# A change to a kernel

A Trainium2 kernel in Tile for eight cores. Each change is traced through the code before it is run; then its result is given, and at the end why.

## The inputs

From the reference program:

~~~python
kernel_name = 'mk_hybrid_d1_jaxref_r8_0cd0e3'
~~~

The reference program's inputs, by name, type and shape, before any split over the cores:

~~~text
L0_attn_a_x: bfloat16 [4, 512, 128]
L0_attn_a_proj_w: bfloat16 [2, 128, 512]
L0_attn_a_proj_b: bfloat16 [2, 512]
L0_attn_a_reto_w: bfloat16 [2, 128, 128]
L0_attn_a_reto_b: bfloat16 [2, 128]
L0_attn_a_ln1_g: bfloat16 [2, 128]
L0_attn_a_ln1_b: bfloat16 [2, 128]
L0_attn_a_ln2_g: bfloat16 [2, 128]
L0_attn_a_ln2_b: bfloat16 [2, 128]
L0_attn_a_ffn1_w: bfloat16 [2, 128, 512]
L0_attn_a_ffn1_b: bfloat16 [2, 512]
L0_attn_a_ffn2_w: bfloat16 [2, 512, 128]
L0_attn_a_ffn2_b: bfloat16 [2, 128]
L0_attn_a_lnf_g: bfloat16 [128]
L0_attn_a_lnf_b: bfloat16 [128]
L0_attn_b_Wq: bfloat16 [16, 128, 8]
L0_attn_b_Wk: bfloat16 [16, 128, 8]
L0_attn_b_Wv: bfloat16 [16, 128, 8]
L0_attn_b_Wo: bfloat16 [128, 128]
L0_attn_b_bo: bfloat16 [128]
L0_ffn_gate_w: bfloat16 [128, 8]
L0_ffn_w1: bfloat16 [8, 128, 512]
L0_ffn_w3: bfloat16 [8, 128, 512]
L0_ffn_w2: bfloat16 [8, 512, 128]
~~~

## The kernel

This version passes the check below.

~~~python
import numpy as np
import ml_dtypes
from concourse import mybir
import concourse.bass as bass
AF = mybir.ActivationFunctionType
ALU = mybir.AluOpType
AX = mybir.AxisListType
F32 = mybir.dt.float32
BF = mybir.dt.bfloat16
HF = mybir.dt.float16
NEG = -1e30
EPS = 1e-5
def input_shard_spec():
    return {"L0_attn_a_x": (("core_a", "core_b"), None, None)}
def _tables():
    gamma = np.float32(1.0) - np.float32(2.0) ** (-5.0 - np.arange(16, dtype=np.float32))
    g = np.repeat(gamma.astype(np.float64), 8)
    hd = np.arange(128)
    r = np.arange(128)
    var = ((hd[:, None] % 32) // 8 == np.arange(4)[None, :]).astype(np.float64)
    block = (hd[:, None] // 8 == hd[None, :] // 8).astype(np.float64)
    ident = np.eye(128)
    tri = (r[None, :] >= r[:, None]).astype(np.float64)
    onesexp = np.broadcast_to((np.arange(32)[None, :] // 8 == np.arange(4)[:, None]).astype(np.float64).reshape(1, 128), (128, 128))
    wvmask = np.broadcast_to(var.T.reshape(1, 512), (128, 512))
    cb = np.concatenate([ident, tri, block, onesexp, wvmask], axis=1)
    pb, pf = [], []
    for half in (0, 1):
        oA, pA, oB, pB = half, 1 - half, 3 - half, 2 + half
        fA, fB = float(half == 1), float(half == 0)
        pos = lambda c: c * 128 + r
        tq = np.stack([g[:, None] ** pos(c)[None, :] for c in (oA, oB)], 1).reshape(128, 256)
        tk = np.stack([g[:, None] ** -pos(c)[None, :].astype(float) for c in (oA, oB)], 1).reshape(128, 1, 256)
        tk = (tk * var[:, :, None]).reshape(128, 1024)
        tkn = np.stack([s * g[None, :] ** -pos(c)[:, None].astype(float) for c, s in ((oA, 1), (pA, 1), (oB, 1), (pB, fB))], 1).reshape(128, 512)
        sc = np.stack([np.full(128, fA), np.full(128, fB)], 1)
        aug = np.zeros((128, 5))
        aug[9::32, 0] = -60000.0
        aug[10::32, 1] = -60000.0
        aug[8::32, 2:5] = 1.0
        aug[9::32, 3] = 60000.0 * (half == 0)
        aug[10::32, 4] = 60000.0 * (half == 1)
        pf.append(np.concatenate([tq, tk, tkn, aug, sc], axis=1))
        causal_n = np.where(r[None, :] <= r[:, None], 0.0, NEG)
        causal_t = causal_n.T
        pb.append(np.concatenate([causal_n, causal_t, block * fA], axis=1))
    return (cb.astype(ml_dtypes.bfloat16), np.stack(pb).astype(ml_dtypes.bfloat16), np.stack(pf).astype(np.float32))
def kernel(tc, ins, outs):
    nc = tc.nc
    V, S, T, G, SP = nc.vector, nc.scalar, nc.tensor, nc.gpsimd, nc.sync
    out = outs[0]
    I = {k.replace("L0_attn_a_", "a_").replace("L0_attn_b_", "b_").replace("L0_ffn_", "f_"): v for k, v in ins.items()}
    cb_np, pb_np, pf_np = _tables()
    cb_d, pb_d, pf_d = nc.inline_tensor(cb_np, "cb"), nc.inline_tensor(pb_np, "pb"), nc.inline_tensor(pf_np, "pf")
    pid = nc.partition_id()
    half = pid % 2
    peer = (pid // 2) * 2 + (1 - half)
    groups = [list(range(8))]
    with (
        tc.sbuf_pool(name="const", bufs=1) as cp,
        tc.sbuf_pool(name="work", bufs=2) as wp,
        tc.psum_pool(name="pbig", bufs=3) as pbig,
        tc.psum_pool(name="psm", bufs=2) as psm,
    ):
        def big():
            return pbig.tile([128, 1024], F32, name="big", tag="big")
        def small():
            return psm.tile([128, 512], F32, name="sm", tag="sm")
        def smallb():
            return psm.tile([128, 512], BF, name="smb", tag="sm")
        def smallh():
            return psm.tile([128, 512], HF, name="smh", tag="sm")
        def load(shape, dt, src, name, eng=SP):
            t = cp.tile(shape, dt, name=name)
            eng.dma_start(out=t[:], in_=src)
            return t
        x0 = cp.tile([128, 4, 128], BF, name="x0")
        xd = I["a_x"][0]
        for s, off in enumerate((half, 1 - half, 3 - half, half + 2)):
            SP.dma_start(out=x0[:, s, :], in_=xd[bass.ds(off * 128, 128), :])
        cb = load(list(cb_np.shape), BF, cb_d[:, :], "cbt", S)
        vec = cp.tile([16, 128], BF, name="vec")
        for k, nm in enumerate(("a_ln1_g", "a_ln1_b", "a_ln2_g", "a_ln2_b")):
            S.dma_start(out=vec[2 * k:2 * k + 2, :], in_=I[nm][:, :])
        S.dma_start(out=vec[8:16, :], in_=I["a_proj_b"][:, :].rearrange("l (c d) -> (l c) d", c=4))
        pw = load([128, 2, 512], BF, I["a_proj_w"][:, :, :].rearrange("l d f -> d l f"), "pw")
        pf = load([128, pf_np.shape[2]], F32, pf_d[bass.ds(half, 1), :, :].rearrange("o p f -> p (o f)"), "pft")
        pb = load([128, pb_np.shape[2]], BF, pb_d[bass.ds(half, 1), :, :].rearrange("o p f -> p (o f)"), "pbt")
        brow = {}
        for nm, w in (("a_proj_b", 512), ("a_reto_b", 128), ("a_ffn1_b", 512), ("a_ffn2_b", 128)):
            t = cp.tile([1, 2, w], BF, name=nm + "row")
            SP.dma_start(out=t[:], in_=I[nm][:, :].unsqueeze(0))
            brow[nm] = t
        rw = load([128, 2, 128], BF, I["a_reto_w"][:, :, :].rearrange("l d f -> d l f"), "rw")
        f1 = load([128, 2, 512], BF, I["a_ffn1_w"][:, :, :].rearrange("l d f -> d l f"), "f1")
        f2 = load([128, 2, 4, 128], BF, I["a_ffn2_w"][:, :, :].rearrange("l (p c) d -> p l c d", c=4), "f2")
        lnf = cp.tile([128, 2, 128], BF, name="lnf")
        SP.dma_start(out=lnf[:, 0, :], in_=I["a_lnf_g"][:].unsqueeze(0).broadcast_to([128, 128]))
        SP.dma_start(out=lnf[:, 1, :], in_=I["a_lnf_b"][:].unsqueeze(0).broadcast_to([128, 128]))
        gwb = load([128, 8], BF, I["f_gate_w"][:, :], "gwb")
        w1 = load([128, 8, 512], BF, I["f_w1"][:, :, :].rearrange("e d f -> d e f"), "w1")
        w3 = load([128, 8, 512], BF, I["f_w3"][:, :, :].rearrange("e d f -> d e f"), "w3")
        w2 = load([128, 8, 4, 128], BF, I["f_w2"][:, :, :].rearrange("e (p c) d -> p e c d", c=4), "w2")
        wqkv = cp.tile([128, 3, 16, 8], BF, name="wqkv")
        for k, nm in enumerate(("b_Wq", "b_Wk", "b_Wv")):
            SP.dma_start(out=wqkv[:, k, :, :], in_=I[nm][:, :, :].rearrange("h d k -> d h k"))
        wo = load([128, 128], BF, I["b_Wo"][:, :], "wo")
        bo = load([1, 128], BF, I["b_bo"][:].unsqueeze(0), "bo")
        identb, tri, block = cb[:, 0:128], cb[:, 128:256], cb[:, 256:384]
        idh = cp.tile([128, 128], HF, name="idh")
        V.tensor_copy(idh[:], identb)
        ident = idh[:]
        onesexp = cb[:, 384:512].rearrange("p (i c) -> p i c", i=4)
        wvmask = cb[:, 512:1024].rearrange("p (i c) -> p i c", i=4)
        tq = pf[:, 0:256]
        tk = pf[:, 256:1280].rearrange("p (i n) -> p i n", i=4)
        tkn = pf[:, 1280:1792].rearrange("p (s c) -> p s c", s=4)
        aug = lambda c: pf[:, 1792 + c:1793 + c]
        fA, fB = pf[:, 1797:1798], pf[:, 1798:1799]
        mN, mT = pb[:, 0:128], pb[:, 128:256]
        blockA = pb[:, 256:384]
        ones = cp.tile([1, 512], BF, name="ones")
        V.memset(ones[:], 1.0)
        vt = smallb()
        T.transpose(vt[:, 0:16], vec[:], identb[0:16, 0:16])
        vT = cp.tile([128, 16], F32, name="vT")
        V.tensor_copy(vT[:], vt[:, 0:16])
        hb = cp.tile([128, 2], F32, name="hb")
        V.tensor_scalar(hb[:], vT[:, 8:16].rearrange("p (l c) -> p l c", l=2)[:, :, 3], 0.5, None, ALU.mult)
        wvx = cp.tile([128, 3, 4, 128], BF, name="wvx")
        bvx = cp.tile([1, 2, 4, 128], BF, name="bvx")
        for l in range(2):
            V.tensor_tensor(wvx[:, l], pw[:, l, 256:384].unsqueeze(1).broadcast_to([128, 4, 128]), wvmask, ALU.mult)
            V.tensor_tensor(bvx[:, l], brow["a_proj_b"][:, l, 256:384].unsqueeze(1).broadcast_to([1, 4, 128]), wvmask[0:1], ALU.mult)
        mhalf = cp.tile([128, 4], F32, name="mhalf")
        V.memset(mhalf[:], -0.5)
        def rsqrt(o, v, n):
            ve = wp.tile([128, n], F32, name="ve%d" % n, tag="ve")
            V.tensor_scalar(ve[:], v, EPS, None, ALU.add)
            G.tensor_tensor(o, ve[:], mhalf[:, 0:n], ALU.pow)
        def ln_stats(x, n, tag):
            st = wp.tile([128, n, 6], F32, name="st" + tag, tag="st")
            mv = wp.tile([128, n, 2], F32, name="mv" + tag, tag="mv")
            for t in range(n):
                V.bn_stats(st[:, t, :], x[:, t, :])
            for t in range(n):
                V.bn_aggr(mv[:, t, :], st[:, t, :])
            rs = wp.tile([128, n], F32, name="rs" + tag, tag="rs")
            rsqrt(rs[:], mv[:, :, 1], n)
            return mv, rs
        def normalize(x, mv, rs, n, dt, tag):
            xh = wp.tile([128, n, 128], dt, name="xh" + tag, tag="xh" + str(dt))
            for t in range(n):
                V.tensor_scalar(xh[:, t, :], x[:, t, :], mv[:, t, 0:1], rs[:, t:t + 1], ALU.subtract, ALU.mult)
            return xh
        mv, rs = ln_stats(x0, 4, "0")
        xr = cp.tile([128, 2, 128], F32, name="xr")
        for t in range(2):
            V.tensor_scalar(xr[:, t, :], x0[:, 2 * t, :], mv[:, 2 * t, 0:1], rs[:, 2 * t:2 * t + 1], ALU.subtract, ALU.mult)
        vr = wp.tile([128, 4], F32, name="vr")
        V.tensor_tensor(vr[:], mv[:, :, 1], rs[:], ALU.mult)
        V.tensor_tensor(vr[:], vr[:], rs[:], ALU.mult)
        rsqrt(vr[:], vr[:], 4)
        V.tensor_tensor(vr[:], vr[:], rs[:], ALU.mult)
        xh = normalize(x0, mv, vr, 4, HF, "l0")
        ubuf = cp.tile([128, 2, 128], BF, name="ubuf")
        uall = cp.tile([128, 8, 256], BF, name="uall")
        for l in range(2):
            nt = 4 if l == 0 else 2
            if l == 1:
                mv, rs = ln_stats(xr, 2, "a1")
                xh = normalize(xr, mv, rs, 2, HF, "a1")
            pt = smallh()
            for t in range(nt):
                T.transpose(pt[:, t * 128:(t + 1) * 128], xh[:, t, :], ident)
            xT = wp.tile([128, nt, 128], HF, name="xT%d" % l)
            V.tensor_scalar(xT[:], pt[:, 0:nt * 128].rearrange("p (t n) -> p t n", t=nt), vT[:, l:l + 1], vT[:, 2 + l:3 + l], ALU.mult, ALU.add)
            own = [0, 2] if l == 0 else [0, 1]
            xo_ap = xT[:, 0::2, :] if l == 0 else xT[:]
            pbias = lambda c: vT[:, 8 + 4 * l + c:9 + 4 * l + c]
            qk = big()
            T.matmul(qk[:, 0:256], lhsT=pw[:, l, 0:128], rhs=xo_ap, start=True, stop=True)
            T.matmul(qk[:, 512:768], lhsT=pw[:, l, 128:256], rhs=xo_ap, start=True, stop=True)
            T.matmul(qk[:, 256:512], lhsT=pw[:, l, 384:512], rhs=xo_ap, start=True, stop=True)
            qT = wp.tile([128, 256], BF, name="qT")
            V.scalar_tensor_tensor(qT[:], qk[:, 0:256], pbias(0), tq, ALU.add, ALU.mult)
            kx = wp.tile([128, 4, 256], BF, name="kx")
            V.scalar_tensor_tensor(kx[:], qk[:, 512:768].unsqueeze(1).broadcast_to([128, 4, 256]), pbias(1), tk, ALU.add, ALU.mult)
            xob = wp.tile([128, 256], HF, name="xob")
            S.activation(xob[:], qk[:, 256:512], AF.Identity, bias=pbias(3))
            th = wp.tile([128, 256], HF, name="th")
            S.activation(th[:], qk[:, 256:512], AF.Tanh, bias=hb[:, l:l + 1], scale=0.5)
            gt = wp.tile([128, 256], HF, name="gt")
            V.scalar_tensor_tensor(gt[:], th[:], 1.0, xob[:], ALU.add, ALU.mult)
            kn = wp.tile([128, nt, 128], BF, name="kn%d" % l)
            vn = wp.tile([128, nt, 128], HF, name="vn%d" % l)
            for t in range(nt):
                if l == 0 and t == 2:
                    continue
                pk = small()
                T.matmul(pk[:, 0:256], lhsT=xT[:, t, :], rhs=pw[:, l, 128:384], start=True, stop=False)
                T.matmul(pk[:, 0:256], lhsT=ones[:, 0:128], rhs=brow["a_proj_b"][:, l, 128:384], start=False, stop=True)
                slot = t if l == 0 else 2 * t
                V.tensor_tensor(kn[:, t, :], pk[:, 0:128], tkn[:, slot, :], ALU.mult)
                S.copy(vn[:, t, :], pk[:, 128:256])
            vx = wp.tile([128, 2, 4, 128], HF, name="vx")
            for t in range(2):
                pv = small()
                T.matmul(pv[:], lhsT=xT[:, own[t], :], rhs=wvx[:, l], start=True, stop=False)
                T.matmul(pv[:], lhsT=ones[:, 0:128], rhs=bvx[:, l], start=False, stop=True)
                S.copy(vx[:, t], pv[:].rearrange("p (i c) -> p i c", i=4))
            sA = wp.tile([128, 128], BF, name="sA")
            sB = wp.tile([128, 128], BF, name="sB")
            if l == 0:
                pu = small()
                T.matmul(pu[:, 0:128], lhsT=kn[:, 1, :], rhs=vn[:, 1, :], start=True, stop=True)
                T.matmul(pu[:, 128:256], lhsT=kn[:, 0, :], rhs=vn[:, 0, :], start=True, stop=False)
                T.matmul(pu[:, 128:256], lhsT=kn[:, 1, :], rhs=vn[:, 1, :], start=False, stop=False)
                T.matmul(pu[:, 128:256], lhsT=kn[:, 3, :], rhs=vn[:, 3, :], start=False, stop=True)
                V.tensor_tensor(sA[:], pu[:, 0:128], blockA, ALU.mult)
                V.tensor_tensor(sB[:], pu[:, 128:256], block, ALU.mult)
            else:
                pu = small()
                for t in range(2):
                    T.matmul(pu[:, t * 128:(t + 1) * 128], lhsT=kn[:, t, :], rhs=vn[:, t, :], start=True, stop=True)
                V.tensor_tensor(ubuf[:], pu[:, 0:256].rearrange("p (t c) -> p t c", t=2), block.unsqueeze(1).broadcast_to([128, 2, 128]), ALU.mult)
                with tc.collective(replica_groups=groups, shared_outs=[uall[:]], sems=1, stream="u") as cc:
                    (recv,) = cc.sems
                    n = cc.remote_dma_broadcast_einops(uall[:], ubuf[:].rearrange("p t c -> p (t c)"), remote_sem=recv, repeat="R p f -> S p R f")
                    cc.wait_inc(recv, n, acquire=[uall[:]])
            scT = wp.tile([128, 2, 4, 4, 128], HF, name="scT")
            for t in range(2):
                for jp in range(2):
                    ps = big()
                    for i in range(4):
                        for jj in range(2):
                            j = 2 * jp + jj
                            T.matmul(ps[:, jj * 512 + i * 128: jj * 512 + (i + 1) * 128], lhsT=kx[32 * j:32 * j + 32, i, t * 128:(t + 1) * 128], rhs=qT[32 * j:32 * j + 32, t * 128:(t + 1) * 128], start=True, stop=True)
                    V.tensor_tensor(scT[:, t, 2 * jp:2 * jp + 2].rearrange("p j i n -> p (j i) n"), ps[:].rearrange("p (a n) -> p a n", n=128), tri.unsqueeze(1).broadcast_to([128, 8, 128]), ALU.mult)
            ret = small()
            for t in range(2):
                for i in range(4):
                    for j in range(4):
                        T.matmul(ret[32 * j:32 * j + 32, t * 128:(t + 1) * 128], lhsT=vx[:, t, i, 32 * j:32 * j + 32], rhs=scT[:, t, j, i, :], start=(t == 0 and i == 0), stop=False, skip_group_check=True, tile_position=(0, 32 * j))
            if l == 1:
                rB = wp.tile([128, 256], BF, name="rB")
                V.tensor_copy(rB[:], uall[:, bass.ds(peer, 1), :].rearrange("p o f -> p (o f)"))
                V.tensor_scalar(sA[:], rB[:, 0:128], fA, None, ALU.mult)
                V.tensor_tensor(sB[:], rB[:, 0:128], ubuf[:, 0, :], ALU.add)
                V.scalar_tensor_tensor(sB[:], rB[:, 128:256], fB, sB[:], ALU.mult, ALU.add)
            T.matmul(ret[:, 0:128], lhsT=sA[:], rhs=qT[:, 0:128], start=False, stop=True, skip_group_check=True)
            T.matmul(ret[:, 128:256], lhsT=sB[:], rhs=qT[:, 128:256], start=False, stop=True, skip_group_check=True)
            gd = wp.tile([128, 256], HF, name="gd")
            V.scalar_tensor_tensor(gd[:], ret[:, 0:256], 0.5, gt[:], ALU.mult, ALU.mult)
            po = small()
            for t in range(2):
                T.matmul(po[:, t * 128:(t + 1) * 128], lhsT=gd[:, t * 128:(t + 1) * 128], rhs=rw[:, l, :], start=True, stop=False)
                T.matmul(po[:, t * 128:(t + 1) * 128], lhsT=ones[:, 0:128], rhs=brow["a_reto_b"][:, l, :], start=False, stop=True)
            V.tensor_tensor(xr[:], po[:, 0:256].rearrange("p (t c) -> p t c", t=2), xr[:], ALU.add)
            mv, rs = ln_stats(xr, 2, "f%d" % l)
            xh2 = normalize(xr, mv, rs, 2, HF, "f%d" % l)
            pt = smallh()
            for t in range(2):
                T.transpose(pt[:, t * 128:(t + 1) * 128], xh2[:, t, :], ident)
            xT2 = wp.tile([128, 256], HF, name="xT2")
            V.tensor_scalar(xT2[:], pt[:, 0:256], vT[:, 4 + l:5 + l], vT[:, 6 + l:7 + l], ALU.mult, ALU.add)
            hh = wp.tile([128, 4, 256], HF, name="hh")
            f1v = f1[:, l, :].rearrange("p (q c) -> p c q", c=4)
            b1v = brow["a_ffn1_b"][:, l, :].rearrange("p (q c) -> p c q", c=4)
            ph = big()
            for c in range(4):
                T.matmul(ph[:, c * 256:(c + 1) * 256], lhsT=f1v[:, c, :], rhs=xT2[:], start=True, stop=False)
                T.matmul(ph[:, c * 256:(c + 1) * 256], lhsT=b1v[:, c, :], rhs=ones[:, 0:256], start=False, stop=True)
                if c % 2 == 1:
                    S.activation(hh[:, c - 1:c + 1, :], ph[:, (c - 1) * 256:(c + 1) * 256].rearrange("p (c n) -> p c n", c=2), AF.Gelu)
            pf2 = small()
            for t in range(2):
                for c in range(4):
                    T.matmul(pf2[:, t * 128:(t + 1) * 128], lhsT=hh[:, c, t * 128:(t + 1) * 128], rhs=f2[:, l, c, :], start=(c == 0), stop=False)
                T.matmul(pf2[:, t * 128:(t + 1) * 128], lhsT=ones[:, 0:128], rhs=brow["a_ffn2_b"][:, l, :], start=False, stop=True)
            V.tensor_tensor(xr[:], pf2[:, 0:256].rearrange("p (t c) -> p t c", t=2), xr[:], ALU.add)
        mv, rs = ln_stats(xr, 2, "lf")
        xhf = normalize(xr, mv, rs, 2, F32, "lf")
        x1 = cp.tile([128, 2, 128], F32, name="x1")
        V.tensor_tensor(xhf[:], xhf[:], lnf[:, 0:1, :].broadcast_to([128, 2, 128]), ALU.mult)
        V.tensor_tensor(xhf[:], xhf[:], lnf[:, 1:2, :].broadcast_to([128, 2, 128]), ALU.add)
        V.tensor_tensor(x1[:], xhf[:], x0[:, 0::2, :], ALU.add)
        def moe(x, odt, nm):
            mv, rs = ln_stats(x, 2, nm)
            xh = normalize(x, mv, rs, 2, HF, nm)
            pt = smallh()
            for t in range(2):
                T.transpose(pt[:, t * 128:(t + 1) * 128], xh[:, t, :], ident)
            xT = wp.tile([128, 256], HF, name="xTm")
            V.tensor_copy(xT[:], pt[:, 0:256])
            pl = small()
            for t in range(2):
                T.matmul(pl[:, t * 8:(t + 1) * 8], lhsT=xT[:, t * 128:(t + 1) * 128], rhs=gwb[:], start=True, stop=True)
            lg = wp.tile([128, 2, 8], F32, name="lg")
            V.tensor_copy(lg[:], pl[:, 0:16].rearrange("p (t e) -> p t e", t=2))
            mx = wp.tile([128, 2, 8], F32, name="mx")
            for t in range(2):
                V.max(out=mx[:, t, :], in_=lg[:, t, :])
            sm = wp.tile([128, 2], F32, name="smid")
            V.tensor_tensor(sm[:], mx[:, :, 0], mx[:, :, 1], ALU.add)
            df = wp.tile([128, 2, 8], F32, name="df")
            for t in range(2):
                V.tensor_scalar(df[:, t, :], lg[:, t, :], 2.0, sm[:, t:t + 1], ALU.mult, ALU.subtract)
            tg = wp.tile([128, 2, 8], F32, name="tg")
            S.activation(tg[:], df[:], AF.Tanh, scale=0.5)
            ge = wp.tile([128, 2, 8], F32, name="ge")
            for t in range(2):
                V.tensor_scalar(ge[:, t, :], lg[:, t, :], mx[:, t, 1:2], None, ALU.is_ge)
            gate = wp.tile([128, 2, 8], HF, name="gate")
            V.scalar_tensor_tensor(gate[:].rearrange("p t e -> p (t e)"), tg[:].rearrange("p t e -> p (t e)"), 1.0, ge[:].rearrange("p t e -> p (t e)"), ALU.add, ALU.mult)
            xg = wp.tile([128, 8, 256], HF, name="xg")
            acc = small()
            def gates(q):
                pg = big()
                for e4 in range(4):
                    e = 4 * q + e4
                    for t in range(2):
                        T.matmul(pg[:, e4 * 256 + t * 128: e4 * 256 + (t + 1) * 128], lhsT=gate[:, t, e:e + 1].broadcast_to([128, 128]), rhs=ident, start=True, stop=True)
                V.tensor_tensor(xg[:, 4 * q:4 * q + 4, :], pg[:].rearrange("p (e n) -> p e n", e=4), xT[:].unsqueeze(1).broadcast_to([128, 4, 256]), ALU.mult)
            def up(e, w, rhs):
                p = big()
                wv = w[:, e, :].rearrange("p (q c) -> p c q", c=4)
                for c in range(4):
                    T.matmul(p[:, c * 256:(c + 1) * 256], lhsT=wv[:, c, :], rhs=rhs, start=True, stop=True)
                return p
            sil = wp.tile([128, 8, 1024], HF, name="sil", bufs=1)
            hs = wp.tile([128, 8, 4, 256], HF, name="hs", bufs=1)
            def silu(e):
                a = up(e, w1, xT[:])
                S.activation(sil[:, e, :], a[:], AF.Silu)
            def down(e):
                for t in range(2):
                    for c in range(4):
                        T.matmul(acc[:, t * 128:(t + 1) * 128], lhsT=hs[:, e, c, t * 128:(t + 1) * 128], rhs=w2[:, e, c, :], start=(e == 0 and t == 0 and c == 0), stop=(e == 7 and c == 3), skip_group_check=True)
            silu(0)
            silu(1)
            gates(0)
            gates(1)
            for e in range(8):
                b = up(e, w3, xg[:, e, :])
                V.tensor_tensor(hs[:, e].rearrange("p c n -> p (c n)"), b[:], sil[:, e, :], ALU.mult)
                if e + 2 < 8:
                    silu(e + 2)
                if e > 0:
                    down(e - 1)
            down(7)
            xo = cp.tile([128, 2, 128], odt, name="xo" + nm)
            V.scalar_tensor_tensor(xo[:].rearrange("p t c -> p (t c)"), acc[:, 0:256], 0.5, x[:].rearrange("p t c -> p (t c)"), ALU.mult, ALU.add)
            return xo
        x2 = moe(x1, F32, "m0")
        V.tensor_tensor(wvx[:, 2], wqkv[:, 2].rearrange("p h k -> p (h k)").unsqueeze(1).broadcast_to([128, 4, 128]), wvmask, ALU.mult)
        wx = cp.tile([128, 2, 4, 128], BF, name="wx")
        G.memset(wx[:], 0.0)
        for k in range(2):
            for i in range(4):
                G.tensor_copy(wx[:, k, i].rearrange("p (j c) -> p j c", j=4)[:, :, 0:8], wqkv[:, k].rearrange("p (j i) d -> p i j d", i=4)[:, i])
        pwo = smallb()
        T.transpose(pwo[:, 0:128], wo[:], identb)
        woT = cp.tile([128, 128], BF, name="woT")
        V.tensor_copy(woT[:], pwo[:, 0:128])
        mv, rs = ln_stats(x2, 2, "at")
        xh = normalize(x2, mv, rs, 2, HF, "at")
        pt = smallh()
        for t in range(2):
            T.transpose(pt[:, t * 128:(t + 1) * 128], xh[:, t, :], ident)
        xTo = cp.tile([128, 2, 128], HF, name="xTo")
        V.tensor_copy(xTo[:], pt[:, 0:256].rearrange("p (t n) -> p t n", t=2))
        xall = cp.tile([128, 8, 256], HF, name="xall")
        with tc.collective(replica_groups=groups, shared_outs=[xall[:]], sems=1, stream="x") as cc:
            (recv,) = cc.sems
            n = cc.remote_dma_broadcast_einops(xall[:], xTo[:].rearrange("p t n -> p (t n)"), remote_sem=recv, repeat="R p f -> S p R f")
            cc.wait_inc(recv, n, acquire=[xall[:]])
        xTp = cp.tile([128, 2, 128], HF, name="xTp")
        qx = cp.tile([128, 4, 2, 128], HF, name="qx")
        qx2 = cp.tile([128, 4, 2, 128], HF, name="qx2")
        kx = cp.tile([128, 4, 4, 128], HF, name="kxb")
        vx = cp.tile([128, 4, 4, 128], HF, name="vxb")
        nmx = cp.tile([128, 2, 4, 128], HF, name="nmx")
        V.memset(nmx[:], 0.0)
        def proj(w, src):
            p = big()
            for i in range(4):
                T.matmul(p[:, i * 256:(i + 1) * 256], lhsT=wx[:, w, i], rhs=src[:], start=True, stop=True)
            return p[:].rearrange("p (i t n) -> p i t n", i=4, t=2)
        def vproj(src, o):
            for t in range(2):
                pv = small()
                T.matmul(pv[:], lhsT=src[:, t, :], rhs=wvx[:, 2], start=True, stop=True)
                V.tensor_copy(vx[:, 2 * t + o], pv[:].rearrange("p (i c) -> p i c", i=4))
        p = proj(0, xTo)
        for t in range(2):
            V.tensor_scalar(qx[:, :, t, :], p[:, :, t, :], aug(t), None, ALU.add)
        p = proj(1, xTo)
        S.activation(kx[:, :, 0::2, :], p, AF.Identity, bias=aug(2))
        vproj(xTo, 0)
        V.tensor_copy(xTp[:].rearrange("p t n -> p (t n)"), xall[:, bass.ds(peer, 1), :].rearrange("p o f -> p (o f)"))
        p = proj(1, xTp)
        for t in range(2):
            S.activation(kx[:, :, 2 * t + 1, :], p[:, :, t, :], AF.Identity, bias=aug(3 + t))
        vproj(xTp, 1)
        nd = small()
        first = [True] * 4
        grp = [(0, (0, 1)), (0, (2, 3))] + [(1, (i,)) for i in range(4)]
        def pass1(g):
            t, il = grp[g]
            nb = 2 + 2 * t
            W = nb * 128
            for jp in range(2):
                ps = big()
                for ii, i in enumerate(il):
                    for jj in range(2):
                        j = 2 * jp + jj
                        o = jj * 512 + ii * W
                        T.matmul(ps[:, o:o + W], lhsT=qx[32 * j:32 * j + 32, i, t, :], rhs=kx[32 * j:32 * j + 32, i, 0:nb, :], start=(ii == 0), stop=False, skip_group_check=True)
                for jj in range(2):
                    for ii in range(len(il)):
                        o = jj * 512 + (ii + 1) * W
                        T.matmul(ps[:, o - 256:o - 128], lhsT=identb, rhs=mN, start=False, stop=True, skip_group_check=True)
                V.tensor_reduce(nmx[:, t, il[0]:il[-1] + 1, 64 * jp + 8:64 * jp + 64:32].rearrange("p i j -> p j i"), ps[:].rearrange("p (j i n) -> p j i n", j=2, n=W), AX.X, ALU.max, negate=True)
        def pass2(g):
            t, il = grp[g]
            nb = 2 + 2 * t
            W = nb * 128
            pq = small()
            for ii, i in enumerate(il):
                T.matmul(pq[:, ii * 128:(ii + 1) * 128], lhsT=wx[:, 0, i], rhs=xTo[:, t, :], start=True, stop=False)
                T.matmul(pq[:, ii * 128:(ii + 1) * 128], lhsT=nmx[:, t, i, :], rhs=ident, start=False, stop=True)
            S.activation(qx2[:, il[0]:il[-1] + 1, t, :], pq[:, 0:128 * len(il)].rearrange("p (i n) -> p i n", n=128), AF.Identity, bias=aug(t))
            pT = wp.tile([128, 4, len(il), W], HF, name="pT%d" % t, tag="pT", bufs=3)
            for jp in range(2):
                ps = big()
                for ii, i in enumerate(il):
                    for b in range(nb):
                        for jj in range(2):
                            j = 2 * jp + jj
                            o = jj * 512 + ii * W + b * 128
                            T.matmul(ps[:, o:o + 128], lhsT=kx[32 * j:32 * j + 32, i, b, :], rhs=qx2[32 * j:32 * j + 32, i, t, :], start=(ii == 0 and b == 0), stop=False, skip_group_check=True)
                for jj in range(2):
                    for ii in range(len(il)):
                        o = jj * 512 + (ii + 1) * W
                        T.matmul(ps[:, o - 256:o - 128], lhsT=identb, rhs=mT, start=False, stop=True, skip_group_check=True)
                S.activation(pT[:, 2 * jp:2 * jp + 2], ps[:].rearrange("p (j i n) -> p j i n", j=2, n=W), AF.Exp, scale=float(1.0 / np.sqrt(8.0)))
            return pT
        def av(g, pT):
            t, il = grp[g]
            nb = 2 + 2 * t
            for ii, i in enumerate(il):
                for b in range(nb):
                    for j in range(4):
                        T.matmul(nd[32 * j:32 * j + 32, t * 128:(t + 1) * 128], lhsT=vx[:, b, i, 32 * j:32 * j + 32], rhs=pT[:, j, ii, b * 128:(b + 1) * 128], start=first[j], stop=False, skip_group_check=True, tile_position=(0, 32 * j))
                        first[j] = False
                    for j in range(4):
                        T.matmul(nd[32 * j:32 * j + 32, 256 + t * 128:256 + (t + 1) * 128], lhsT=onesexp[:, i, :], rhs=pT[:, j, ii, b * 128:(b + 1) * 128], start=False, stop=(t == 1 and i == 3 and b == nb - 1), skip_group_check=True, tile_position=(0, 32 * j))
        pTs = {}
        for g in range(8):
            if g < 6:
                pass1(g)
            if 1 <= g <= 6:
                pTs[g - 1] = pass2(g - 1)
            if g >= 2:
                av(g - 2, pTs[g - 2])
        rc = wp.tile([128, 256], F32, name="rc")
        V.reciprocal(rc[:], nd[:, 256:512])
        ao = wp.tile([128, 256], HF, name="ao")
        V.tensor_tensor(ao[:], nd[:, 0:256], rc[:], ALU.mult)
        po = small()
        for t in range(2):
            T.matmul(po[:, t * 128:(t + 1) * 128], lhsT=ao[:, t * 128:(t + 1) * 128], rhs=woT[:], start=True, stop=False)
            T.matmul(po[:, t * 128:(t + 1) * 128], lhsT=ones[:, 0:128], rhs=bo[:], start=False, stop=True)
        x3 = cp.tile([128, 2, 128], F32, name="x3")
        V.tensor_tensor(x3[:], po[:, 0:256].rearrange("p (t c) -> p t c", t=2), x2[:], ALU.add)
        x4 = moe(x3, BF, "m1")
        oall = cp.tile([128, 8, 256], BF, name="oall")
        with tc.collective(replica_groups=groups, shared_outs=[oall[:]], sems=1, stream="o") as cc:
            (recv,) = cc.sems
            n = cc.remote_dma_broadcast_einops(oall[:], x4[:].rearrange("p t n -> p (t n)"), remote_sem=recv, repeat="R p f -> S p R f")
            cc.wait_inc(recv, n, acquire=[oall[:]])
        ov = oall[:].rearrange("p (b h) (t d) -> p b h t d", h=2, t=2)
        od = out[:, :, :].rearrange("b (c p) d -> p b c d", p=128)
        for h in range(2):
            SP.dma_start(out=od[:, :, h, :], in_=ov[:, :, h, 0, :])
            S.dma_start(out=od[:, :, 3 - h, :], in_=ov[:, :, h, 1, :])
~~~

## The check

Each version is built for the chip and then run in the instruction-level simulator with its race detector on. The run must end, and the outputs must be finite and agree with the reference within bounds. A version can fail by a data race, a semaphore race, a deadlock, NaN or inf, wrong values, a read of memory that it has not written, or a refusal by the build. The simulator fills memory that was never written with NaN and refuses most reads of bytes that still belong to an earlier tile. Tile gives a tile its slot at its first write; tiles of one tag take their slots in the order in which the code first writes them, while other ready work may be reordered; a deadlock over slots is found when the kernel is built.

## Change 1, to the kernel above

~~~diff
--- before.py
+++ after.py
@@ -392,82 +392,121 @@
                 pv = small()
                 T.matmul(pv[:], lhsT=src[:, t, :], rhs=wvx[:, 2], start=True, stop=True)
                 V.tensor_copy(vx[:, 2 * t + o], pv[:].rearrange("p (i c) -> p i c", i=4))
-        p = proj(0, xTo)
-        for t in range(2):
-            V.tensor_scalar(qx[:, :, t, :], p[:, :, t, :], aug(t), None, ALU.add)
-        p = proj(1, xTo)
-        S.activation(kx[:, :, 0::2, :], p, AF.Identity, bias=aug(2))
-        vproj(xTo, 0)
-        V.tensor_copy(xTp[:].rearrange("p t n -> p (t n)"), xall[:, bass.ds(peer, 1), :].rearrange("p o f -> p (o f)"))
-        p = proj(1, xTp)
-        for t in range(2):
-            S.activation(kx[:, :, 2 * t + 1, :], p[:, :, t, :], AF.Identity, bias=aug(3 + t))
-        vproj(xTp, 1)
-        nd = small()
+        nd = None
         first = [True] * 4
         grp = [(0, (0, 1)), (0, (2, 3))] + [(1, (i,)) for i in range(4)]
-        def pass1(g):
+        rc = wp.tile([128, 256], F32, name="rc")
+        ao = wp.tile([128, 256], HF, name="ao")
+        pTs = {}
+        def p1mm(g, jp):
             t, il = grp[g]
             nb = 2 + 2 * t
             W = nb * 128
-            for jp in range(2):
-                ps = big()
-                for ii, i in enumerate(il):
-                    for jj in range(2):
-                        j = 2 * jp + jj
-                        o = jj * 512 + ii * W
-                        T.matmul(ps[:, o:o + W], lhsT=qx[32 * j:32 * j + 32, i, t, :], rhs=kx[32 * j:32 * j + 32, i, 0:nb, :], start=(ii == 0), stop=False, skip_group_check=True)
+            ps = big()
+            ops = []
+            for ii, i in enumerate(il):
+                for jj in range(2):
+                    j = 2 * jp + jj
+                    o = jj * 512 + ii * W
+                    ops.append(lambda o=o, j=j, i=i, ii=ii: T.matmul(ps[:, o:o + W], lhsT=qx[32 * j:32 * j + 32, i, t, :], rhs=kx[32 * j:32 * j + 32, i, 0:nb, :], start=(ii == 0), stop=False, skip_group_check=True))
+            def fin():
                 for jj in range(2):
                     for ii in range(len(il)):
                         o = jj * 512 + (ii + 1) * W
                         T.matmul(ps[:, o - 256:o - 128], lhsT=identb, rhs=mN, start=False, stop=True, skip_group_check=True)
                 V.tensor_reduce(nmx[:, t, il[0]:il[-1] + 1, 64 * jp + 8:64 * jp + 64:32].rearrange("p i j -> p j i"), ps[:].rearrange("p (j i n) -> p j i n", j=2, n=W), AX.X, ALU.max, negate=True)
-        def pass2(g):
+            return ops, fin
+        def q2(g):
             t, il = grp[g]
-            nb = 2 + 2 * t
-            W = nb * 128
             pq = small()
             for ii, i in enumerate(il):
                 T.matmul(pq[:, ii * 128:(ii + 1) * 128], lhsT=wx[:, 0, i], rhs=xTo[:, t, :], start=True, stop=False)
                 T.matmul(pq[:, ii * 128:(ii + 1) * 128], lhsT=nmx[:, t, i, :], rhs=ident, start=False, stop=True)
             S.activation(qx2[:, il[0]:il[-1] + 1, t, :], pq[:, 0:128 * len(il)].rearrange("p (i n) -> p i n", n=128), AF.Identity, bias=aug(t))
-            pT = wp.tile([128, 4, len(il), W], HF, name="pT%d" % t, tag="pT", bufs=3)
-            for jp in range(2):
-                ps = big()
-                for ii, i in enumerate(il):
-                    for b in range(nb):
-                        for jj in range(2):
-                            j = 2 * jp + jj
-                            o = jj * 512 + ii * W + b * 128
-                            T.matmul(ps[:, o:o + 128], lhsT=kx[32 * j:32 * j + 32, i, b, :], rhs=qx2[32 * j:32 * j + 32, i, t, :], start=(ii == 0 and b == 0), stop=False, skip_group_check=True)
-                for jj in range(2):
-                    for ii in range(len(il)):
-                        o = jj * 512 + (ii + 1) * W
-                        T.matmul(ps[:, o - 256:o - 128], lhsT=identb, rhs=mT, start=False, stop=True, skip_group_check=True)
-                S.activation(pT[:, 2 * jp:2 * jp + 2], ps[:].rearrange("p (j i n) -> p j i n", j=2, n=W), AF.Exp, scale=float(1.0 / np.sqrt(8.0)))
-            return pT
-        def av(g, pT):
+        def p2mm(g, jp):
             t, il = grp[g]
             nb = 2 + 2 * t
+            W = nb * 128
+            if jp == 0:
+                pTs[g] = wp.tile([128, 4, len(il), W], HF, name="pT%d" % t, tag="pT", bufs=3)
+            pT = pTs[g]
+            ps = big()
+            ops = []
             for ii, i in enumerate(il):
                 for b in range(nb):
+                    for jj in range(2):
+                        j = 2 * jp + jj
+                        o = jj * 512 + ii * W + b * 128
+                        ops.append(lambda o=o, j=j, i=i, b=b, ii=ii: T.matmul(ps[:, o:o + 128], lhsT=kx[32 * j:32 * j + 32, i, b, :], rhs=qx2[32 * j:32 * j + 32, i, t, :], start=(ii == 0 and b == 0), stop=(ii == len(il) - 1 and b == nb - 1), skip_group_check=True))
+            def fin():
+                S.activation(pT[:, 2 * jp:2 * jp + 2], ps[:].rearrange("p (j i n) -> p j i n", j=2, n=W), AF.Exp, scale=float(1.0 / np.sqrt(8.0)))
+                d = pT[:, 2 * jp:2 * jp + 2, :, W - 256:W - 128]
+                G.affine_select(out=d, in_=d, pattern=[[0, 2], [0, len(il)], [1, 128]], compare_op=ALU.is_ge, fill=0.0, base=0, channel_multiplier=-1)
+            return ops, fin
+        def both(a, b):
+            (o1, f1_), (o2, f2_) = a, b
+            n = max(len(o1), len(o2)) // 2
+            for k in range(n):
+                for o in (o1, o2):
+                    for f in o[2 * k:2 * k + 2]:
+                        f()
+            f2_()
+            f1_()
+        def one(a):
+            for f in a[0]:
+                f()
+            a[1]()
+        def av(g):
+            t, il = grp[g]
+            pT = pTs[g]
+            nb = 2 + 2 * t
+            order = [b for b in range(nb) if b != nb - 2] + [nb - 2]
+            for b in order:
+                for ii, i in enumerate(il):
                     for j in range(4):
                         T.matmul(nd[32 * j:32 * j + 32, t * 128:(t + 1) * 128], lhsT=vx[:, b, i, 32 * j:32 * j + 32], rhs=pT[:, j, ii, b * 128:(b + 1) * 128], start=first[j], stop=False, skip_group_check=True, tile_position=(0, 32 * j))
                         first[j] = False
                     for j in range(4):
-                        T.matmul(nd[32 * j:32 * j + 32, 256 + t * 128:256 + (t + 1) * 128], lhsT=onesexp[:, i, :], rhs=pT[:, j, ii, b * 128:(b + 1) * 128], start=False, stop=(t == 1 and i == 3 and b == nb - 1), skip_group_check=True, tile_position=(0, 32 * j))
-        pTs = {}
-        for g in range(8):
-            if g < 6:
-                pass1(g)
-            if 1 <= g <= 6:
-                pTs[g - 1] = pass2(g - 1)
-            if g >= 2:
-                av(g - 2, pTs[g - 2])
-        rc = wp.tile([128, 256], F32, name="rc")
-        V.reciprocal(rc[:], nd[:, 256:512])
-        ao = wp.tile([128, 256], HF, name="ao")
-        V.tensor_tensor(ao[:], nd[:, 0:256], rc[:], ALU.mult)
+                        T.matmul(nd[32 * j:32 * j + 32, 256 + t * 128:256 + (t + 1) * 128], lhsT=onesexp[:, i, :], rhs=pT[:, j, ii, b * 128:(b + 1) * 128], start=False, stop=(t == 1 and i == 3 and b == order[-1]), skip_group_check=True, tile_position=(0, 32 * j))
+        def norm(t):
+            c = slice(t * 128, (t + 1) * 128)
+            V.reciprocal(rc[:, c], nd[:, 256 + t * 128:384 + t * 128])
+            V.tensor_tensor(ao[:, c], nd[:, c], rc[:, c], ALU.mult)
+        ET = mybir.EngineType
+        with tc.manual_schedule(engines={ET.PE, ET.DVE, ET.Activation}):
+            p = proj(0, xTo)
+            for t in range(2):
+                V.tensor_scalar(qx[:, :, t, :], p[:, :, t, :], aug(t), None, ALU.add)
+            p = proj(1, xTo)
+            S.activation(kx[:, :, 0::2, :], p, AF.Identity, bias=aug(2))
+            vproj(xTo, 0)
+            V.tensor_copy(xTp[:].rearrange("p t n -> p (t n)"), xall[:, bass.ds(peer, 1), :].rearrange("p o f -> p (o f)"))
+            p = proj(1, xTp)
+            S.activation(kx[:, :, 1, :], p[:, :, 0, :], AF.Identity, bias=aug(3))
+            one(p1mm(0, 0))
+            one(p1mm(0, 1))
+            S.activation(kx[:, :, 3, :], p[:, :, 1, :], AF.Identity, bias=aug(4))
+            one(p1mm(1, 0))
+            vproj(xTp, 1)
+            q2(0)
+            nd = small()
+            for g in range(6):
+                if g < 5:
+                    both(p2mm(g, 0), p1mm(g + 1, 1))
+                else:
+                    one(p2mm(g, 0))
+                if g < 4:
+                    both(p2mm(g, 1), p1mm(g + 2, 0))
+                else:
+                    one(p2mm(g, 1))
+                if g > 0:
+                    av(g - 1)
+                if g < 5:
+                    q2(g + 1)
+                if g == 3:
+                    norm(0)
+            av(5)
+            norm(1)
         po = small()
         for t in range(2):
             T.matmul(po[:, t * 128:(t + 1) * 128], lhsT=ao[:, t * 128:(t + 1) * 128], rhs=woT[:], start=True, stop=False)
~~~

### Trace

1. Hunks in order.
 - The straight-line projections move into a later `with tc.manual_schedule(engines={ET.PE, ET.DVE, ET.Activation})` block. They touch `qx`, `kx`, `vx`, `xTp` and tags `big` and `sm`.
 - `nd = small()` becomes `nd = None`, assigned inside the block. `rc` and `ao` are created earlier.
 - `pass1` becomes `p1mm(g, jp)`, a list of matmul closures plus a finisher.
 - `pass2` splits into `q2(g)` and `p2mm(g, jp)`. The `mT` matmuls go, and `G.affine_select` on `pT` comes in after the Exp.
 - `both` and `one` issue the closures.
 - `av` is reordered so that block `nb - 2` comes last. `norm(t)` splits the final division.
 - The new main loop runs over `g` from 0 to 5.

2. Names. Is `nd` seen by `av` and `norm`? Both read it as a variable of `kernel` at call time. `nd = small()` comes before the loop, and the first `av` is at g=1. The lambdas bind `o, j, i, b, ii` as defaults; `t`, `nb`, `W`, `ps` and `pT` belong to one call of `p1mm` or `p2mm`. Late binding therefore mixes nothing. The name `f1_` does not shadow `f1`.

3. Does `both` issue every closure?
 - g=0: `p2mm(0,0)` has 2·2·2 = 8 ops and `p1mm(1,1)` has 2·2 = 4. n = 4, so pairs k=0..3 cover 8 and the shorter list runs out after k=1.
 - g=1: 8 against `p1mm(2,1)` with 1·2 = 2.
 - g=4: `p2mm(4,0)` has 1·4·2 = 8 against 2.
 
 All lengths are even, so nothing is dropped. The finishers come after all matmuls of both lists.

4. Coverage of pass 1. `p1mm(0,0)`, `p1mm(0,1)` and `p1mm(1,0)` run before the loop. Trip g adds (g+1,1) for g<5 and (g+2,0) for g<4, giving (1,1),(2,0),(2,1),(3,0),(3,1),(4,0),(4,1),(5,0),(5,1). All twelve occur once. `q2(g+1)` at the end of trip g reads `nmx` of group g+1: half 1 was reduced in that trip, half 0 one trip earlier or before the loop. `q2(0)` follows both halves of group 0.

5. Operands of the early pass 1. `p1mm(0,*)` has nb = 2 and reads `kx[..., 0:2, :]`. Slot 0 comes from `kx[:, :, 0::2, :]` and slot 1 from the Activation with `aug(3)`, both earlier. Slot 3 is written with `aug(4)` between, and the first group with nb = 4 is `p1mm(2,0)` in trip 0. `vx` slots 1 and 3 come from `vproj(xTp, 1)` before the first `av`. No unwritten bytes are read.

6. Slots of `big` (3 slots of two banks), by first write: B0 proj q, B1 proj k, B2 proj of peer, B3 p1(0,0), B4 p1(0,1), B5 p1(1,0), B6 p2(0,0), B7 p1(1,1), B8 p2(0,1), B9 p1(2,0).
 - B3 needs B0, freed by the two DVE adds into `qx`. B4 needs B1, freed by the ACT write of `kx`.
 - B5 needs B2, whose second reader, the `aug(4)` activation, stands before `p1mm(1, 0)` in the code. It depends on no pass-1 result, so ACT reaches it.
 - B6 needs B3's reduce, B7 B4's, B8 B5's, B9 the Exp on B6. Each was issued earlier.
 - Middle trip g=3: p2(3,0), p1(4,1), p2(3,1), p1(5,0). Each waits on a tile three back, whose reader is in an earlier finisher.
 - Trip 5 has two tiles only.
 
 No fixed-order engine waits on something behind it, so no cycle arises.

7. Slots of `sm` (2 slots). `nd` is created before the loop but first written in `av(0)` at g=1. Order of first writes: pv, pv, pv, pv, pq(0), pq(1), nd, pq(2), pq(3) and so on. Each pq is freed by the ACT write of `qx2`, which depends only on earlier PE work. When `nd` arrives pq(0) is free, and pq(2) takes pq(1)'s slot. From then one slot alternates, while `nd` holds the other until `norm(1)`; `po` takes the spare. The tag `pT` has 3 buffers, and `av(g-1)` follows `p2mm(g, 1)`, so at most two are live. That fits.

8. Does the mask still say the same? `mT` was `causal_n.T`: zero where p ≤ n, added to columns `o - 256:o - 128`. The replacement works on `d = pT[:, 2 * jp:2 * jp + 2, :, W - 256:W - 128]`, columns 0:128 for W=256 and 256:384 for W=512, the same block `nb - 2`. Pattern `[[0, 2], [0, len(il)], [1, 128]]` with `channel_multiplier=-1` gives n − p ≥ 0: keep where k ≤ q, else 0. The shapes match. GpSimd touches SBUF only, which the Trainium skill requires since it cannot access PSUM.

9. Could the unmasked Exp overflow fp16? The row maximum `nmx` still covers the masked scores only, so an entry above the diagonal can exceed 1. It becomes inf only past an exponent of about 11. Queries and keys come from normalised rows over 8 dimensions with the factor 1/√8, so exponents of order one are plausible. The weights' scale is not printed, so this stays a residual risk. The peer blocks stay masked by the −60000·60000 product. An overflow would be replaced by the select, though only after being stored.

10. PSUM flags in `p2mm`: `start` on ii=0, b=0 for each jj, and jj picks its own bank (`jj * 512`). One start per bank, later columns overwrite on cleared bits, and the stop falls on the last op. In `both`, p2 of jp=0 uses row tiles 0 and 1 while p1 of jp=1 uses 2 and 3, in other tiles and so other banks. Different row tiles never share a bank at once here. The K=128 mask matmul in p1's finisher touches only p1's own banks, after their row-tile writes, and its 128 rows include those of the row tile before it.

11. `av`: the first b of t=0 is 1 with order [1, 0]; at ii=0 four starts, one per quadrant, precede the denominators. Later columns find clear bits and overwrite. For t=1 the order is [0, 1, 3, 2], stopping at i=3, b=2. The sum does not depend on order.

12. `norm(0)` at g=3 follows `av(2)`; t=0 ended with `av(1)` at g=2, so columns 0:128 and 256:384 are final. But `av(3)` then writes other columns of the same bank. Is this a bank conflict? `nd` is one tile, and Tile orders two engines on one bank of one tensor, so the reciprocal and multiply come between `av(2)` and `av(3)`. The PSUM page of the Trainium skill allows a synchronised read mid-accumulation, and VectorE does not change `has_written`. `ao` takes one PSUM input and one SBUF input, which is legal. `norm(1)` completes the other halves before `po`.

13. The in-place select on GpSimd follows the ACT Exp and precedes the `av` reads of block `nb - 2`. All are accesses to tile `pT`, so dependencies are tracked; manual ordering fixes issue order only for the named engines. Whether `manual_schedule` has further rules cannot be seen in the printed lines.

14. Weighing: no fault was followed to a failure. The riskiest new access is the DVE read of `nd` in `norm(0)` between PE writes to the same bank, closed by Tile's bank ordering on the single tile `nd`. The riskiest slot is B5, closed by the `aug(4)` activation standing before `p1mm(1, 0)`. What remains is the Exp range and the unseen rules of the scheduling block. A pass is expected.

Verdict before the run: it passes the check (chance of passing: 83 in 100).

### Result

The version produced NaN or inf.

~~~text
concourse.bass_interp.WorkerFailure: Worker process crashed during simulation: 1 (exit code 1), 2 (exit code 1), 3 (exit code 1), 4 (exit code 1), 5 (exit code 1), 6 (exit code 1), 7 (exit code 1), 8 (exit code 1)
Worker 1 raised bass_rust.NonfiniteError: pT0_952 has 574 nonfinite elements, 0.8758544921875%
(The other workers' errors are in this exception's `raised`, and on stderr.)
~~~

## Trying a fix

Step 9 names this fault. `pT0_952` is group 0 or 1's fp16 tile; 574 at 0.8758544921875% means 65536 elements, which is `d`, 128·2·2·128. Its above-diagonal Exp overflowed before `G.affine_select`. The mask must precede Exp, hence the `mT` matmuls, also for `pT1`.

~~~diff
--- before.py
+++ after.py
@@ -438,9 +438,11 @@
                         j = 2 * jp + jj
                         o = jj * 512 + ii * W + b * 128
-                        ops.append(lambda o=o, j=j, i=i, b=b, ii=ii: T.matmul(ps[:, o:o + 128], lhsT=kx[32 * j:32 * j + 32, i, b, :], rhs=qx2[32 * j:32 * j + 32, i, t, :], start=(ii == 0 and b == 0), stop=(ii == len(il) - 1 and b == nb - 1), skip_group_check=True))
+                        ops.append(lambda o=o, j=j, i=i, b=b, ii=ii: T.matmul(ps[:, o:o + 128], lhsT=kx[32 * j:32 * j + 32, i, b, :], rhs=qx2[32 * j:32 * j + 32, i, t, :], start=(ii == 0 and b == 0), stop=False, skip_group_check=True))
             def fin():
+                for jj in range(2):
+                    for ii in range(len(il)):
+                        o = jj * 512 + (ii + 1) * W
+                        T.matmul(ps[:, o - 256:o - 128], lhsT=identb, rhs=mT, start=False, stop=True, skip_group_check=True)
                 S.activation(pT[:, 2 * jp:2 * jp + 2], ps[:].rearrange("p (j i n) -> p j i n", j=2, n=W), AF.Exp, scale=float(1.0 / np.sqrt(8.0)))
-                d = pT[:, 2 * jp:2 * jp + 2, :, W - 256:W - 128]
-                G.affine_select(out=d, in_=d, pattern=[[0, 2], [0, len(il)], [1, 128]], compare_op=ALU.is_ge, fill=0.0, base=0, channel_multiplier=-1)
             return ops, fin
         def both(a, b):
~~~

Adding `mT` brings every score above the diagonal to about -1e30, so Exp stores 0 there and stays at most about 1 elsewhere, under the maximum in `nmx`. The finisher gains four or two matmuls on its own banks, with no new tile or slot. The manual schedule and the split `norm` remain as changed. A second fault hidden by the early stop is the main risk, and a small one. Chance of passing: 90 in 100.

The patched version passed the check.

The run confirms that masking before the Exp removes the overflow; the patched version was not run on a chip. The patch cures the fault and gives up one part of the change, masking on GpSimd, so that work returns to TensorE. The interleaved schedule, `q2`, the reordered `av` and the split `norm` stay. A `pT` in `BF` would also hold such exponents, at coarser precision, but no run tried it.

## Why change 1 failed

The rule is fp16's range: a scaled excess above about 11.09 passes 65504 and becomes inf, and the check can fail a version for inf even in an intermediate tile. Before the change, the `mT` matmuls added -1e30 for future keys ahead of the Exp. What was left was bounded by `nmx`, which is reduced after `mN` and covers allowed keys only.

On a chip only the checker objects, as far as the printed code shows: the select overwrites those entries with `fill=0.0` before `av` reads them. No chip run was made.

The trace in hindsight. Step 9 reached the place and let it go. It computed the limit of about 11, then assumed "exponents of order one are plausible" without any printed weight scale. It also wrote that an overflow would be replaced "only after being stored" and did not join that to the check, which lists NaN or inf as a failure beside wrong values.

The code showed that the subtracted maximum did not bound these entries. The size of the scores is not printed, so overflow was a strong risk rather than a certainty. Step 8 holds for the values that `av` reads, since the select fills 0.0 whatever the Exp stored; it does not cover the inf that `pT` holds until then. Step 14 named the Exp range as a remainder but still expected a pass. The patched version passed with the rest of the change in place.

To carry over. When a causal mask moves from before an Exp to after it, check whether the subtracted maximum covers the entries now unmasked. If it does not, the subtraction no longer bounds them, and an fp16 output can overflow unless the scores themselves are known to be small enough; a checker that rejects inf on the way can fail before the select zeroes them.
